# A change to a kernel

A Trainium2 kernel in raw Bass. Each change is traced through the code before it is run; then its result is given, and at the end why.

## The inputs

The reference program's inputs, by name, type and shape:

~~~text
x: float32 [8, 256, 256]
ctx_1024: float32 [8, 256, 256]
L0_attn_Wq: float32 [256, 256]
L0_attn_Wk: float32 [256, 256]
L0_attn_Wv: float32 [256, 256]
L0_attn_conv_q: float32 [256, 4]
L0_attn_conv_k: float32 [256, 4]
L0_attn_conv_v: float32 [256, 4]
L0_attn_Wb: float32 [256, 4]
L0_attn_fir_s: float32 [256, 3]
L0_attn_fir_m: float32 [256, 15]
L0_attn_fir_l: float32 [256, 64]
L0_attn_gW1: float32 [5376, 512]
L0_attn_gb1: float32 [512]
L0_attn_gW2: float32 [512, 20]
L0_attn_gb2: float32 [20]
L0_attn_log_tau: float32 [4]
L0_attn_eps_logit: float32 [4, 5]
L0_attn_norm_w: float32 [64]
L0_attn_Wo: float32 [256, 256]
L0_xattn_q_w: float32 [256, 256]
L0_xattn_q_b: float32 [256]
L0_xattn_k_w: float32 [256, 256]
L0_xattn_k_b: float32 [256]
L0_xattn_v_w: float32 [256, 256]
L0_xattn_v_b: float32 [256]
L0_xattn_o_w: float32 [256, 256]
L0_xattn_o_b: float32 [256]
L0_ffn_gate_w: float32 [256, 8]
L0_ffn_exp_gate: float32 [8, 256, 352]
L0_ffn_exp_up: float32 [8, 256, 352]
L0_ffn_exp_down: float32 [8, 352, 256]
L0_ffn_sh_gate: float32 [2, 256, 352]
L0_ffn_sh_up: float32 [2, 256, 352]
L0_ffn_sh_down: float32 [2, 352, 256]
~~~

## The kernel

This version passes the check below. Parts that the changes do not touch are left out, as marked.

~~~python
from collections import namedtuple
from contextlib import ExitStack
import concourse.bass as bass
from concourse import mybir
F32 = mybir.dt.float32
U32 = mybir.dt.uint32
I32 = mybir.dt.int32
F32R = mybir.dt.float32r
ALU = mybir.AluOpType
ACT = mybir.ActivationFunctionType
AX = mybir.AxisListType
P = 128
B, T, D = 8, 256, 256
KT = D // P
TT = T // P
H, DH = 4, 64
HL = P // DH
NP = TT * H
CH = 32
NCH = P // CH
TAPS = 4
FIRS = (3, 15, 64)
NF = len(FIRS)
NPATH = NF + 2
NS = 4
HF = 2 * D
BLK = 64
NBLK = T // BLK
XH, XD = 16, 16
XG = XH // NCH
NE, NSH, FF = 8, 2, 352
FT = [(0, 128), (128, 128), (256, 96)]
TG = 512
NTOK = B * T
STRIDE = NTOK + P
# ... lines 36 to 44 left out
        self.handle, self.base, self.made = handle, base, 0
    def up(self, n=1):
        self.made += n
        return self.handle, n
# ... lines 49 to 51 left out
    def wait_ge(self, signal, n):
        value = signal.base + n
        if n > 0 and self.known.get(signal.handle.num, 0) < value:
            self.known[signal.handle.num] = value
            self.eng.wait_ge(signal.handle, value)
# ... lines 57 to 62 left out
class Program:
    def __init__(self, nc, ctx):
        self.nc, self.ctx = nc, ctx
        self.pe, self.act, self.dve, self.pool, self.sp = (
            Eng(e) for e in (nc.tensor, nc.scalar, nc.vector, nc.gpsimd, nc.sync))
# ... lines 68 to 77 left out
    def signals(self, phase, names, pairs=""):
        made = [self.counter() for _ in names.split()] + [[self.counter(), self.counter()] for _ in pairs.split()]
        return namedtuple(phase, names.split() + pairs.split())(*made)
# ... lines 81 to 93 left out
def interleave(parts):
    parts = list(parts)
    while parts:
        parts = [g for g in parts if next(g, STOP) is not STOP]
def weave(stages, n, before={}, beside={}):
    for s in range(n + len(stages) - 1):
        if s in before:
            before[s]()
        parts = [stage(s - k) for k, stage in enumerate(stages) if 0 <= s - k < n]
        interleave(parts + [beside[s]] if s in beside else parts)
# ... lines 104 to 108 left out
def idle(b):
# ... lines 110 to 116 left out
HS = [slice(0, DH), slice(DH, P)]
# ... lines 118 to 120 left out
    G, pool = pg.nc.gpsimd, pg.pool
    sb = env.sb
    s = pg.signals("Constants", "mask")
    env.constant = s.mask
    env.ident = sb("ident", [P, P])
    env.causal = sb("causal", [P, P])
    env.exponent = sb("exponent", [P, 2, 40])
    env.extra_row = sb("extra_row", [P, NCH])
# ... lines 129 to 131 left out
    G.affine_select(out=env.ident[:], in_=env.ident[:], compare_op=ALU.not_equal, fill=1.0, base=0, pattern=[[-1, P]],
                    channel_multiplier=1).then_inc(*pool.tick(s.mask))
# ... lines 134 to 136 left out
    G.affine_select(out=env.causal[:], in_=env.causal[:], compare_op=ALU.is_ge, fill=0.0, base=0, pattern=[[1, P]],
                    channel_multiplier=-1).then_inc(*pool.tick(s.mask))
# ... lines 139 to 144 left out
    G.affine_select(out=env.extra_row[:], in_=env.extra_row[:], compare_op=ALU.not_equal, fill=1.0, base=-XD,
                    pattern=[[-CH, NCH]], channel_multiplier=1).then_inc(*pool.tick(s.mask))
def place_counts(env):
    sb = env.sb
    env.expert_no = sb("expert_no", [P, NE])
    env.row_no = sb("row_no", [P, TT])
    env.block_no = sb("block_no", [P, NB])
    env.ones = sb("ones", [P, P])
def make_counts(pg, env):
    G, pool = pg.nc.gpsimd, pg.pool
    s = pg.signals("Counts", "made")
    env.counted = s.made
# ... lines 157 to 162 left out
    for e in range(NE):
        pool.in_turn()
        G.memset(env.expert_no[:, e:e + 1], float(e)).then_inc(*pool.tick(s.made))
SL = CH
HANK_DMAS = 13
NG = B * NP * NCH // P
PAIRS = SL // NCH // 2
SLICES = D // SL
# ... lines 171 to 185 stand in the diff
        def top(n, shape, dt=F32):
            return mem.enter_context(nc.sbuf_tensor(n, shape, dt, side="right"))
        ps, ident = env.ps, env.ident
        win = top("win", [P, KT, B * NBLK, P])
        W = views(top("weights", [P, 3 * KT * D]), 0, KT * D, "p (k d) -> p k d", 3, k=KT)
        n_rows, n_raw, n_tok, n_x = NPATH * HF, 3 * KT * (TAPS - 1 + T), TT * 3 * D, TT * D
        n_conv, n_kt, n_sq, n_diag = 3 * KT * T, KT * TT * P, 2 * TT * D, NP * CH
        n_stage, n_inv, n_filters = NF * BLK * CH, NG * CH * CH, KT * NF * P
        room0 = sb("room0", [P, n_stage])
        rows = views(room0, 0, n_rows, "p (n c) -> p n c", 2, n=NPATH)
        sums = views(room0, 2 * n_rows, HF, "p c -> p c", 2)
        room1 = sb("room1", [P, n_raw + 2 * n_tok + 3 * n_x])
        raw = views(room1, 0, n_raw, "p (j c t) -> p j c t", j=3, c=KT)
        tok = views(room1, n_raw, n_tok, "p (t j d) -> p t j d", 2, t=TT, j=3)
        xin = views(room1, n_raw + 2 * n_tok, n_x, "p (t d) -> p t d", 2, t=TT)
        xT = views(room1, n_raw + 2 * n_tok + 2 * n_x, n_x, "p (k t) -> p k t", k=KT)
        stage = [views(r, 0, n_stage, "p (f t c) -> p f t c", f=NF, t=BLK) for r in (room0, room1)]
        room2 = sb("room2", [P, 2 * n_inv])
        conv = views(room2, 0, n_conv, "p (j c t) -> p j c t", j=3, c=KT)
        kT = views(room2, n_conv, n_kt, "p (c t n) -> p c t n", c=KT, t=TT)
        sq = views(room2, n_inv, n_sq, "p (j t d) -> p j t d", j=2, t=TT)
        diag = views(room2, n_inv + n_sq, n_diag, "p (n j) -> p n j", 2, n=NP)
        small = n_inv + n_sq + 2 * n_diag
        ss, rn = views(room2, small, 2 * NP, "p n -> p n", 2)
        taps = views(room2, small + 4 * NP, 3 * KT * TAPS, "p (j k i) -> p j k i", j=3, k=KT)
# ... lines 211 to 221 stand in the diff
        pool.in_turn()
        G.memset(wpad[:].rearrange("p k f n -> p (k f n)"), 0.0).then_inc(*pool.tick(s.wpad_zero))
        V.memset(raw, 0.0).then_inc(*s.raw_zero.up())
        for i, (lo, hi) in enumerate(((1.0 / DH, 1.0 / DH), (1.0 / DH, 1.0))):
            V.memset(sel[i][:], 0.0).then_inc(*s.sel_zero.up())
            dve.wait_ge(s.sel_zero, i + 1)
# ... lines 228 to 274 left out
        def sp_late_hank(sl):
            sp.wait_ge(s.fir_made, PAIRS * (sl - RING + 1))
            interleave([sp_hank(pg, env, sl)])
# ... lines 278 to 433 left out
        def dve_project(b):
# ... lines 435 to 437 left out
            for j in range(3):
                dve.wait_ge(s.raw_copied, 3 * b + j + 1)
                for tap in range(1, TAPS):
                    for c in range(KT):
                        done = 18 * b + 6 * j + 2 * (tap - 1) + c
# ... lines 443 to 458 left out
        def dve_normalise(b):
# ... lines 460 to 484 left out
        def pool_normalise(b):
            pool.wait_ge(s.ss, b + 1)
            pool.wait_ge(s.tok, 2 * b)
            pool.in_turn()
            G.tensor_scalar(rn[:], ss[:], 1.0, 1e-6, ALU.mult, ALU.add).then_inc(*pool.tick(s.rn_step))
            pool.wait_ge(s.rn_step, 2 * b + 1)
            pool.in_turn()
            G.tensor_tensor(rn[:], rn[:], env.exponent[:, 0, 0:2 * NP], ALU.pow).then_inc(*pool.tick(s.rn_step))
# ... lines 493 to 538 stand in the diff
            pe.wait_ge(s.win_zero, 1)
            pe.wait_ge(s.win_made, B)
            pe.wait_ge(s.raw_copied, 3 * B)
            pe.wait_ge(s.sums_copied, B)
            for sl in range(SLICES):
                pe.wait_ge(env.hank_in[sl % RING], 16 * HANK_DMAS * (sl // RING + 1))
# ... lines 545 to 561 left out
        def act_fir():
            for i in range(2):
                act.wait_ge(s.sums_out[i], 16 * B)
                act.wait_ge(s.tok_out[i], 16 * B // 2)
            for sl in range(SLICES):
                for pair in range(PAIRS):
                    c0 = sl % RING * SL // NCH + pair * 2
                    act.wait_ge(s.fir_made, sl * PAIRS + pair + 1)
# ... lines 570 to 575 stand in the diff
        last = B + 1
        weave([sp_fetch, sp_project, sp_normalise], B, {2: sp_filters}, {4 + sl: sp_first_hank(sl) for sl in range(RING)})
        sp_triangles(B - 1)
# ... lines 579 to 590 stand in the diff
        n_taps = FIRS[f + count - 1]
        for k in range(0, P, 16):
            s0, s1 = max(0, P - n_taps - k - 15), min(BLK, P - k)
            if s0 < s1:
                src = bass.AP(tensor=rt.tensor, offset=((sl * NF + f) * (P + BLK) + s0 + k) * SL,
# ... lines 596 to 603 left out
    env.params = env.top("params", [P, 3 * n_x + n_s])
    q, k, v = views(env.params, 0, n_x, "p (k n) -> p k n", 3, k=KT)
    env.Wx = {"q_w": q, "k_w": k, "v_w": v, "o_w": env.top("xo_w", [P, KT, D])}
    env.Ws = {"q_w": env.top("sq_w", [P, KT, XG, P]), "k_w": views(env.params, 3 * n_x, n_s, "p (k g n) -> p k g n", k=KT, g=XG)}
    env.gate_w = env.top("gate_w", [P, KT, NE])
    env.bq, env.bk = env.top("bq", [P, XG]), env.top("bk", [P, XG])
    env.bv, env.bo = env.top("bv", [P, D]), env.top("bo", [P, D])
def place_tokens_kept(nc, env):
    n_all, n_x, base = NTOK // P * D, TT * D, -(-nc.sbuf_base // 32) * 32
    env.kept = env.sb("kept", [P, N_KEPT])
    env.x2 = views(env.kept, 0, n_all, "p (n d) -> p n d", n=NTOK // P)
    turned = views(env.kept, n_all, n_all, "p (k t) -> p k t", 2, k=KT)
    env.x2T = [nc.alloc_sbuf_tensor_at(f"x2T{part}", [P, KT, NTOK], F32R, offset=base + 4 * n_all * i)
               for i, part in ((1, "hi"), (2, "lo"))]
    env.kS = lambda b, g: turned[g // KT][:, g % KT, b * T:(b + 1) * T]
    env.xin = views(env.kept, 3 * n_all, n_x, "p (t d) -> p t d", 4, t=TT)
    tables = 3 * n_all + 4 * n_x
    env.block_expert, env.spill = views(env.kept, tables, NB, "p n -> p n", 2)
    env.weight_no, env.first_row = (nc.alloc_sbuf_tensor_at(n, [1, NB], I32, offset=base + 4 * (tables + 96 + 48 * i))
                                    for i, n in enumerate(("weight_no", "first_row")))
# ... lines 624 to 634 left out
def pool_cross_parameters(pg, env, landed, made):
    G, pool = pg.nc.gpsimd, pg.pool
# ... lines 637 to 644 left out
    G.tensor_scalar(env.bq[:], env.bq[:], float(XD) ** -0.5, 0.0, ALU.mult, ALU.add).then_inc(*pool.tick(made))
    for c in range(NCH):
        pool.in_turn()
        G.tensor_scalar(env.bk[:], env.bk[:], env.extra_row[:, c:c + 1], 0.0, ALU.add, ALU.add).then_inc(*pool.tick(made))
def phase_delta_and_gate(pg, a, env):
    nc, pe, act, dve, pool, sp = pg.nc, pg.pe, pg.act, pg.dve, pg.pool, pg.sp
    V, S, G = nc.vector, nc.scalar, nc.gpsimd
# ... lines 652 to 658 stand in the diff
    with ExitStack() as mem:
        def sb(n, shape, dt=F32):
            return mem.enter_context(nc.sbuf_tensor(n, shape, dt))
        ps, ident = env.ps, env.ident
        left = [0]
# ... lines 664 to 679 left out
        uT, u, oT = early("p (t c n) -> p t c n", n_x, 3, c=KT, t=TT)
        room = mem.enter_context(nc.sbuf_tensor("delta_room", [P, n_tok + 7 * n_x - 32], F32, side="right"))
        tok = [views(room, 0, n_tok, "p (t j d) -> p t j d", t=TT, j=3), tok1]
        cin = views(room, 0, n_x, "p (t d) -> p t d", 2, t=TT)
        cT = [views(r, at, n_x, "p (k t) -> p k t", k=KT) for r, at in ((room, 2 * n_x), (env.kept, N_KEPT - n_x))]
        y, os_ = (views(room, n_tok + i * 2 * n_x, n_x, "p (t d) -> p t d", 2, t=TT) for i in range(2))
        onT = views(room, n_tok + 4 * n_x, n_x, "p (k t) -> p k t", k=KT)
# ... lines 687 to 694 stand in the diff
        sos = [sb(f"so{i}", [P, NP]) for i in range(2)]
# ... lines 696 to 702 stand in the diff
        nw = sb("nw", [P, 1])
        gb2 = sb("gb2", [P, H * NPATH])
        lt = sb("lt", [P, H])
        eps = sb("eps", [P, H, NPATH])
        t1, t2, itau, keep = (sb(n, [P, H]) for n in ("t1", "t2", "itau", "keep"))
        paths = [sb(f"paths{i}", [P, NPATH, TT, D]) for i in range(3)]
# ... lines 709 to 715 stand in the diff
        def pool_clear():
            pool.wait_ge(fir.fir_made, (RING + 1) * PAIRS)
            for t in g0:
                pool.in_turn()
                G.memset(flat(t[:]), 0.0).then_inc(*pool.tick(s.cleared))
            pool.wait_ge(fir.fir_made, SLICES * PAIRS)
            pool.in_turn()
            G.memset(flat(sbd[:]), 0.0).then_inc(*pool.tick(s.cleared))
            for w in env.Ws.values():
                pool.in_turn()
                G.memset(w[:].rearrange("p k g n -> p (k g n)"), 0.0).then_inc(*pool.tick(s.cleared))
            for w in (env.bq, env.bk):
                pool.in_turn()
                G.memset(w[:], 0.0).then_inc(*pool.tick(s.cleared))
        def sp_first():
# ... lines 731 to 752 stand in the diff
            for h in range(HL):
                nc.sync.dma_start(nw[HS[h], :], a["norm_w"].rearrange("(d o) -> d o", o=1)).then_inc(*s.gate_in.up(16))
            nc.sync.dma_start(gb2[:], a["gb2"].partition_broadcast(P)).then_inc(*s.gate_in.up(16))
            nc.sync.dma_start(lt[:], a["log_tau"].partition_broadcast(P)).then_inc(*s.gate_in.up(16))
            nc.sync.dma_start(flat(eps[:]), a["eps_logit"].rearrange("h n -> (h n)").partition_broadcast(P)).then_inc(*s.gate_in.up(16))
# ... lines 758 to 787 left out
        def pe_await():
            pe.wait_ge(s.gate_in, GATE_IN)
            pe.wait_ge(s.param, PARAM)
        def dve_await():
# ... lines 792 to 804 stand in the diff
            inverses = env.t_dram[:, b // BG, b % BG * CH:(b % BG + 1) * CH]
            for c in range(NCH):
                q = slice(c * CH, (c + 1) * CH)
                nc.sync.dma_start(g0[i][q, :, q], inverses[0].rearrange("(n c) i j -> c i n j", c=NCH)[c]).then_inc(*s.g0_in[i].up(16))
            nc.sync.dma_start(x0[i][:], inverses[1].rearrange("(n c) i j -> (c i) n j", c=NCH)).then_inc(*s.x0_in[i].up(16))
        def sp_invert(b):
# ... lines 811 to 817 stand in the diff
            return t.rearrange("p (q h) j -> p h q j", h=HL)
        def turned(bank, src):
            for c in range(KT):
                for t in range(TT):
                    m = nc.tensor.transpose(ps[:, bank, (c * TT + t) * P:(c * TT + t + 1) * P], src[:, t, c * P:(c + 1) * P], ident[:])
            return m
        def pe_invert(b):
# ... lines 825 to 884 left out
            for n in range(NP):
                q, half = n // HL, HS[n % HL]
# ... lines 887 to 926 left out
        def dve_invert(b):
            i = b % 2
            if b == 0:
                dve_keys(0)
            yield
            dve.wait_ge(s.k_turned, b + 1)
            dve.wait_ge(s.l_made, b)
            V.tensor_copy(kT[:].rearrange("p c t n -> p (c t n)"), ps[:, 0, :]).then_inc(*s.kT.up())
            yield
            yield
            dve.wait_ge(s.q_turned, b + 1)
            dve.wait_ge(s.o_made, b - 1)
            V.tensor_copy(qT[i][:].rearrange("p c t n -> p (c t n)"), ps[:, 2, :]).then_inc(*s.qT.up())
            yield
            dve.wait_ge(s.u1_made, b - 1)
            V.tensor_tensor(heads(vb[i][:]), heads(tok[i][:, :, 2, :]), beta_of(b), ALU.mult).then_inc(*s.vb.up())
            yield
            dve.wait_ge(s.l_made, b + 1)
            for h in range(HL):
                V.tensor_tensor(by_head(lT[i][:])[:, h], ps[:, 1 + h, :].rearrange("p (q j) -> p q j", j=P),
                                env.causal[:].unsqueeze(1).broadcast_to([P, NP // HL, P]), ALU.mult).then_inc(*s.lT.up())
            yield
            yield
            dve.wait_ge(s.gw1_made, b + 1)
            for lo in LOW:
                V.tensor_copy(g0[i][lo:lo + CH, :, lo + CH:lo + 2 * CH],
                              ps[lo:lo + CH, 1, 0:NP * CH].rearrange("p (n j) -> p n j", j=CH)).then_inc(*s.gw.up())
            yield
            yield
            dve.wait_ge(s.gw2_made, b + 1)
            for h, bank in enumerate((3, 0)):
                V.tensor_copy(by_head(g0[i][:])[HS[0], h, :, HS[1]],
                              ps[HS[0], bank, 0:NP // HL * DH].rearrange("p (q j) -> p q j", j=DH)).then_inc(*s.gw.up())
            if b + 1 < B:
                dve_keys(b + 1)
            yield
# ... lines 963 to 968 stand in the diff
                    nc.sync.dma_start(paths[i][:, f, t, :].rearrange("p (k c) -> p k c", c=CH),
                                      env.fir_dram[f].rearrange("k (n p) c -> p n k c", p=P)[:, b * TT + t]).then_inc(*fir_in[i].up(16))
            nc.sync.dma_start(paths[i][:, NPATH - 1], env.tok_dram[b].rearrange("p (t j d) -> p t j d", t=TT, j=3)[:, :, 2]).then_inc(
# ... lines 972 to 1035 left out
        def act_states(b):
# ... lines 1037 to 1049 left out
            S.copy(flat(u[:, 1]), ps[:, 5, 0:KT * P]).then_inc(*s.u.up())
            yield
            act.wait_ge(s.o_made, b + 1)
            act.wait_ge(s.path_turned, b)
            S.copy(oT[:].rearrange("p t c n -> p (t c n)"), ps[:, 4, :]).then_inc(*s.oT.up())
# ... lines 1055 to 1060 stand in the diff
        def dve_states(b):
            i = b % 2
            yield
            dve.wait_ge(s.u0_made, b + 1)
# ... lines 1065 to 1078 left out
        def sp_statistics(b):
            i = b % 2
            sp.wait_ge(s.gx_turned, b - 1)
            nc.sync.dma_start(x_gate[i][:], batch(a["x"], b)).then_inc(*s.x_gate_in[i].up(16))
            yield
        def act_statistics(b):
            i = b % 3
            yield
# ... lines 1087 to 1123 stand in the diff
            i = b % 2
            sp.wait_ge(s.y_add, b - 1)
            nc.sync.dma_start(x_res[i][:], batch(a["x"], b)).then_inc(*s.x_res_in[i].up(16))
            yield
        def pe_gate(b):
            i = b % 2
            pe.wait_ge(s.x_gate_in[i], 16 * (b // 2 + 1))
            pe.wait_ge(s.lgT, b)
            pe.wait_ge(s.stat, 6 * b + 6)
            pe.wait_ge(s.norm, 2 * b + 2)
            for c in range(KT):
                for t in range(TT):
                    m = nc.tensor.transpose(ps[:, 6, (c * TT + t) * P:(c * TT + t + 1) * P], x_gate[i][:, t, c * P:(c + 1) * P], ident[:])
# ... lines 1137 to 1151 stand in the diff
                    yield
            pe.wait_ge(s.gelu, 4 * b + 4)
            pe.wait_ge(s.onT, b)
            for c in range(HF // P):
                m = nc.tensor.matmul(ps[0:H * NPATH, 6, 0:T], gw2[:, c, :], hid[:, c, :], start=(c == 0), stop=(c == HF // P - 1))
            m.then_inc(*s.lg_made.up())
# ... lines 1158 to 1160 left out
            for t in range(TT):
                m = nc.tensor.transpose(ps[:, 7, t * H * NPATH:(t + 1) * H * NPATH], lgT[:, t * P:(t + 1) * P],
                                        ident[0:H * NPATH, 0:H * NPATH])
            m.then_inc(*s.lg_turned.up())
            yield
        def act_gate(b):
            act.wait_ge(s.gx_turned, b + 1)
# ... lines 1168 to 1174 stand in the diff
                act.wait_ge(s.hid_made, 2 * b + c // 2 + 1)
                S.activation(hid[:, c, :], ps[:, 6 + c // 2, (c % 2) * T:(c % 2 + 1) * T], ACT.Gelu,
                             bias=gb1[:, c:c + 1]).then_inc(*s.gelu.up())
                if c % 2:
                    yield
            act.wait_ge(s.lg_made, b + 1)
# ... lines 1181 to 1345 left out
        def sp_context(*batches):
            for b in batches:
                sp.wait_ge(s.s_made, B - 1)
                sp.wait_ge(s.vb, B - 1)
                sp.wait_ge(kv.c_turned, b - 1)
                nc.sync.dma_start(cin[b % 2][:], batch(a["ctx"], b)).then_inc(*kv.c_in[b % 2].up(16))
            yield
# ... lines 1353 to 1357 left out
        def sp_last():
            sp_x1()
            yield from sp_context(6, 7)
# ... lines 1361 to 1392 left out
        def act_keys(b):
            act.wait_ge(s.cross_made, CROSS_MADE)
            for half, name in enumerate((f"K{b}", f"k{b}")):
                act.wait_ge(kv.k_made, 2 * b + half + 1)
                for g in range(2):
                    m = S.activation(env.kS(b, 2 * half + g), kv_bank(name)[:, g * T:(g + 1) * T], ACT.Identity,
                                     bias=env.bk[:, 2 * half + g:2 * half + g + 1])
                m.then_inc(*kv_copied(name).up())
        def dve_values(b):
# ... lines 1402 to 1407 stand in the diff
                    piece(b)
                yield
        C, K = pe_context, pe_keys_values
        pe_beside = {10: rounds({0: ((C, 0), (C, 1)), 1: ((K, 0),), 2: ((C, 2),), 4: ((K, 1), (C, 3)), 5: ((K, 2), (C, 4))}),
                     11: rounds({0: ((K, 3),), 2: ((C, 5),), 3: ((K, 4), (C, 6)), 4: ((K, 5), (C, 7)), 5: ((K, 6), (K, 7))})}
# ... lines 1413 to 1422 stand in the diff
        weave([pe_invert, pe_states, idle, pe_gate, pe_project_out], B, {3: pe_await}, pe_beside)
        weave([act_invert, act_states, act_statistics, act_gate, act_project_out], B, {2: act_parameters}, act_beside)
        weave([dve_invert, dve_states, dve_statistics, dve_gate, dve_project_out], B, {2: dve_parameters, 3: dve_await}, dve_beside)
        pool_clear()
# ... lines 1427 to 1430 left out
    pg.leave([x for name, x in env.projected._asdict().items() if name not in env.done])
# ... lines 1432 to 1435 left out
    env.raw, env.rawd = sb("w_raw", [P, 2, KT, FF]), sb("wd_raw", [P, len(FT), D])
    env.w = [sb(f"w{part}", [P, 2, KT, FF], F32R) for part in ("hi", "lo")]
    env.wd = [sb(f"wd{part}", [P, len(FT), D], F32R) for part in ("hi", "lo")]
# ... lines 1439 to 1441 left out
    nc, sp, s = pg.nc, pg.sp, env.weights
# ... lines 1443 to 1456 left out
    G, pool, s = pg.nc.gpsimd, pg.pool, env.weights
# ... lines 1458 to 1470 left out
    env.cross_room = room = env.sb("cross_room", [P, 2 * NCH * TT * T + 3 * XG * T + 2 * TT * XH * CH + TT * XG * P + KT * T])
    *env.sg, h0, h1 = views(room, 0, TG, "p n -> p n", 4)
    env.h = [h0, h1]
    env.hT = [[nc.alloc_sbuf_tensor_at(f"hT{part}{i}", [P, len(FT), TG], F32R, offset=base + 4 * (4 * TG + (2 * i + k) * n_hT))
               for k, part in enumerate(("hi", "lo"))] for i in range(2)]
    spare = 4 * TG + 4 * n_hT
    env.wdr = [views(r, at, n_down, "p (e n) -> p e n", e=NE) for r, at in
               ((env.params, 0), (room, spare), (env.kept, 3 * NTOK // P * D))]
    env.tables = room[:, spare + n_down:]
def phase_cross(pg, a, env):
    nc, pe, act, dve, pool, sp = pg.nc, pg.pe, pg.act, pg.dve, pg.pool, pg.sp
    V, S, G = nc.vector, nc.scalar, nc.gpsimd
# ... lines 1483 to 1488 left out
    x_in, shared = [*env.kv.x_in0, *env.kv.x_in1], [*s.shared0, s.shared1[0]]
    with ExitStack() as mem:
        def sb(n, shape, dt=F32):
            return mem.enter_context(nc.sbuf_tensor(n, shape, dt))
        ps, ident = env.ps, env.ident
        Wx, Ws, gate_w, bq, bk, bv, bo = env.Wx, env.Ws, env.gate_w, env.bq, env.bk, env.bv, env.bo
        xin, kS = env.xin, env.kS
        room, at = env.cross_room, 0
# ... lines 1497 to 1503 left out
        xT = views(room, at + TT * XG * P, KT * T, "p (k t) -> p k t", k=KT)
# ... lines 1505 to 1510 left out
        lgT = env.params[0:NE, NE * D:NE * D + T]
# ... lines 1512 to 1728 left out
                m = nc.tensor.matmul(bank("lgT", b)[0:NE, 0:T], gate_w[:, k, :], onT[:, k, :], start=(k == 0), stop=(k == 1))
# ... lines 1730 to 1763 left out
        def dve_output(b):
            i = b % 2
            for t in range(TT):
                dve.wait_ge(s.oT_turned, 2 * b + t + 1)
                src = head_pairs(bank(f"o{t}", b))
# ... lines 1769 to 1897 left out
        def sp_last():
            sp.wait_ge(s.pv_made, XG * B)
            sp.wait_ge(s.ex, SLOTS * B)
            sp.wait_ge(s.mx_turned, 2 * B)
            sp.wait_ge(s.blank_out, s.blank_out.made)
            sp_routed_down(0)
            sp_routed_down(1)
            copied(sp, "y", B - 1)
            sp_routed_down(2)
# ... lines 1907 to 1915 left out
        def beside(units, tables=None):
# ... lines 1917 to 1939 left out
    env.rows_out = rows_out
def place_tokens(pg, env, s):
    V, dve = pg.nc.vector, pg.dve
    n_t, at = NTOK // P, [0]
# ... lines 1944 to 1948 left out
    last = at[0]
    past = take(NB * NE, "p (b e) -> p b e", e=NE)
    at[0] = last
# ... lines 1952 to 1962 left out
        step(V.scalar_tensor_tensor(out=count, in0=no[:], scalar=-float(STRIDE), in1=full, op0=ALU.mult, op1=ALU.add))
# ... lines 1964 to 1976 left out
        step(V.scalar_tensor_tensor(out=first_f, in0=env.block_expert, scalar=float(STRIDE), in1=least, op0=ALU.mult, op1=ALU.add))
# ... lines 1978 to 1989 left out
class Shared:
    def __init__(self, pg, env, s, e):
        self.pg, self.env, self.s, self.e = pg, env, s, e
# ... lines 1993 to 1995 left out
    def result(self, down):
        tg, half = down
        bank = 4 if self.e == 0 else 4 + 2 * (tg % 2) + half
        return tg, half, (self.e * NG_X + tg) * 2 + half, bank, 1 if self.e == 0 else 4
    def pe(self, tokens=None):
        nc, pe, env, s, e = self.pg.nc, self.pg.pe, self.env, self.s, self.e
        ps, w, wd, sw = env.ps, env.w, env.wd, env.weights
        for up, down in units():
# ... lines 2004 to 2017 left out
            if down:
                tg, half, d, bank, others = self.result(down)
# ... lines 2020 to 2031 left out
        S, act, env, s, e = self.pg.nc.scalar, self.pg.act, self.env, self.s, self.e
        for up, down in units():
# ... lines 2034 to 2043 left out
    def dve(self, tokens=None, finish=None):
        V, dve, env, s, e = self.pg.nc.vector, self.pg.dve, self.env, self.s, self.e
        finishing = []
        for up, down in units():
# ... lines 2048 to 2054 left out
            if down:
                tg, half, d, bank, others = self.result(down)
# ... lines 2057 to 2073 left out
    def pool(self, at=None):
        G, pool, env, s = self.pg.nc.gpsimd, self.pg.pool, self.env, self.s
        for k, (up, down) in enumerate(units()):
# ... lines 2077 to 2086 left out
    for _ in program:
        pass
def phase_experts(pg, a, env):
    nc, pe, act, dve, pool, sp = pg.nc, pg.pe, pg.act, pg.dve, pg.pool, pg.sp
    V, S, G = nc.vector, nc.scalar, nc.gpsimd
    s, y_out = env.experts, [pg.unused() for _ in range(4)]
    ps, ident, acc, wr, wdr = env.ps, env.ident, env.x2, env.wr, env.wdr
    out = a["out"].rearrange("b (t p) d -> p (b t) d", p=P)
    with ExitStack() as inner:
        def sb(n, shape, dt=F32):
            return inner.enter_context(nc.sbuf_tensor(n, shape, dt))
# ... lines 2098 to 2105 left out
        x_in = [*s.x_in0, *s.x_in1]
        units_up = (NTOK // TG) * len(FT)
        for rows in env.rows_out:
# ... lines 2109 to 2117 left out
        def sp_blocks():
            for j in range(NB):
# ... lines 2120 to 2123 left out
                row = nc.sync.value_load(env.first_row[0:1, j:j + 1], min_val=0, max_val=NE * STRIDE)
# ... lines 2125 to 2223 left out
    with ExitStack() as inner:
        def sb(n, shape, dt=F32):
            return inner.enter_context(nc.sbuf_tensor(n, shape, dt))
# ... lines 2227 to 2236 left out
        for rows in y_out:
            sp.wait_ge(rows, rows.made)
        def sp_results():
            for n in range(B):
                sp.wait_ge(s.added, 2 * (n - 3))
                for k in range(2):
                    rows = env.y2_dram[k * NTOK + n * T:k * NTOK + (n + 1) * T]
# ... lines 2244 to 2287 left out
def decoder_program(nc, a, plan):
    with ExitStack() as ctx:
        pg = Program(nc, ctx)
        env = Env()
        env.sb = lambda n, shape, dt=F32: ctx.enter_context(nc.sbuf_tensor(n, shape, dt))
        env.ps = ctx.enter_context(nc.psum_tensor("ps", [P, 8, 512], F32))
        env.tok_dram = nc.dram_tensor("tok_dram", [B, P, TT * 3 * D], F32).ap()
# ... lines 2295 to 2300 stand in the diff
        env.rt_dram = nc.dram_tensor("rt_dram", [SLICES, NF, P + BLK, SL], F32).ap()
        env.fir_out, env.hank_zero, env.hank_in = pg.counter(), pg.counter(), [pg.counter() for _ in range(RING)]
        make_constants(pg, env)
        with ExitStack() as mem:
            env.hank = [mem.enter_context(nc.sbuf_tensor(f"hank{i}", [P, NF, BLK, SL], F32)) for i in range(RING)]
            phase_project_invert_and_fir(pg, a, env)
        env.top = lambda n, shape, dt=F32: ctx.enter_context(nc.sbuf_tensor(n, shape, dt, side="right"))
        env.xs_dram = nc.dram_tensor("xs_dram", [NE * STRIDE + P, XW], F32).ap()
        place_cross_parameters(env)
        env.done = ("wpad_zero", "wpad", "sel_zero", "sel_made", "filters_turned", "filters_copied", "xT_turned", "xT_copied",
                    "beta_made", "tanh", "first", "mac", "silu")
# ... lines 2312 to 2317 left out
        env.y2_dram = nc.dram_tensor("y2_dram", [NROWS, D], F32).ap()
# ... lines 2319 to 2335 left out
def kernel(**inputs):
# ... lines 2337 to 2346 left out
    _, plan = build({})
# ... lines 2348 to 2351 left out
~~~

## The check

Each version is built for the chip and then run in the instruction-level simulator with its race detector on. The run must end, and the outputs must be finite and agree with the reference within bounds. A version can fail by a data race, a semaphore race, a deadlock, NaN or inf, wrong values, a read of memory that it has not written, or a refusal by the build. The simulator fills memory that was never written with NaN and refuses most reads of bytes that still belong to an earlier tile.

## Change 1, to the kernel above

~~~diff
--- before.py
+++ after.py
@@ -171,15 +171,17 @@
 RING = P // SL
 BG = B // NG
 ROW = 24
+ST_ROWS = 2 * NPATH * H + 2 * 2 * H
+GATE_ROWS, HALVES = ST_ROWS + 2 * NF * SLICES, 2 * NF
 def views(room, at, size, pattern, count=1, **sizes):
     made = [room[:, at + i * size:at + (i + 1) * size].rearrange(pattern, **sizes) for i in range(count)]
     return made if count > 1 else made[0]
 def phase_project_invert_and_fir(pg, a, env):
     nc, pe, act, dve, pool, sp = pg.nc, pg.pe, pg.act, pg.dve, pg.pool, pg.sp
     V, S, G = nc.vector, nc.scalar, nc.gpsimd
-    s = pg.signals("Project", "weights wpad_zero wpad raw_zero sel_zero sel_made filters_turned filters_copied filters_out xT_turned xT_copied raw_made raw_copied beta_made tanh beta first mac silu "
-                   "sums_made sums_copied conv_turned sq v_copied ss rn_step tok kT_turned kT_copied a_made diag win_zero win_made fir_made stage_copied",
-                   "x_in rows_in sums_out tok_out diag_out am_in inv_set inv_step turned inv_out")
+    s = pg.signals("Project", "weights inv_set halves_out wpad_zero wpad raw_zero sel_zero sel_made filters_turned filters_copied filters_out xT_turned xT_copied raw_made raw_copied beta_made tanh beta first mac silu "
+                   "inv_step turned halved sums_made sums_copied conv_turned sq v_copied ss rn_step tok kT_turned kT_copied a_made diag win_zero win_made fir_made stage_copied",
+                   "x_in rows_in sums_out tok_out diag_out am_in inv_out")
     with ExitStack() as mem:
         def sb(n, shape, dt=F32):
             return mem.enter_context(nc.sbuf_tensor(n, shape, dt))
@@ -211,11 +213,12 @@
         wb = views(room2, small + 4 * NP + 3 * KT * TAPS, KT * H, "p (k h) -> p k h", k=KT)
         sel = views(room2, small + 4 * NP + 3 * KT * TAPS + KT * H, NPATH * CH, "p (n m) -> p n m", 2, n=NPATH)
         inv = views(room2, 0, n_inv, "p (g i j) -> p g i j", g=NG, i=CH)
-        tmp = views(room2, n_inv, CH * CH, "p (i j) -> p i j", i=CH)
+        tmp = views(room2, n_inv, n_inv, "p (g i j) -> p g i j", g=NG, i=CH)
         room3 = sb("room3", [P, n_inv])
         filters = views(room3, 0, n_filters, "p (k r f c) -> p k r f c", k=KT, r=RING, f=NF)
         wpad = views(room3, n_filters, n_filters, "p (k f n) -> p k f n", k=KT, f=NF)
         am = views(room3, 0, n_inv, "p (g i j) -> p g i j", g=NG, i=CH)
+        env.halves = views(env.hank[2].rearrange("p f s c -> p (f s c)"), 3 * BLK * SL // 4, HALVES * BLK, "p (k f t) -> p k f t", k=2, f=NF)
         no_taps = env.hank[0][0:BLK, 0, 0:SLICES * NF, :]
         gw1_rows = a["gW1"][D:, :].rearrange("(n g p) c -> p g n c", n=NPATH, p=P)
         w1s_rows = env.w1s_dram.rearrange("(s n h) c -> s n h c", n=NPATH, h=H)
@@ -493,46 +496,70 @@
             yield
         def sp_inverses(g):
             for k, src in ((1, inv), (0, am)):
-                if k:
-                    sp.wait_ge(s.inv_step[g], 2 * (CH - 1))
-                else:
-                    sp.wait_ge(s.turned[g], 1)
+                sp.wait_ge(*((s.turned, 1) if k == 0 else (s.inv_step, ROWS_DONE)))
                 nc.sync.dma_start(env.t_dram[k, g].rearrange("p i j -> p (i j)"),
                                   src[:, g].rearrange("p i j -> p (i j)")).then_inc(*s.inv_out[g].up(16))
-        def sp_stage(c):
-            sp.wait_ge(s.stage_copied, (c + 1) * RING * PAIRS)
+        def act_stage(c):
+            act.wait_ge(s.stage_copied, (c + 1) * RING * PAIRS)
             for f in range(NF):
-                nc.sync.dma_start(env.fir_dram[f, c * NCH:(c + 1) * NCH].rearrange("q (n t) d -> (q n) (t d)", t=BLK),
-                                  stage[c][:, f].rearrange("p t d -> p (t d)")).then_inc(*env.fir_out.up(16))
-        def dve_invert(g):
-            x, am_ = inv[:, g], am[:, g]
+                nc.scalar.dma_start(env.fir_dram[f, c * NCH:(c + 1) * NCH].rearrange("q (n t) d -> (q n) (t d)", t=BLK),
+                                    stage[c][:, f].rearrange("p t d -> p (t d)")).then_inc(*env.fir_out.up(16))
+        ALONE = 12
+        ROWS_DONE = 2 * (2 * ALONE + CH - 1 - ALONE)
+        def dve_row(g, n, j):
+            gs, below, left, shape = slice(g, g + n), slice(j + 1, CH), slice(0, j + 1), [P, n, CH - 1 - j, j + 1]
+            x, t, done = inv[:, gs, below, left], tmp[:, 0:n, below, left], s.inv_step.made
+            dve.wait_ge(s.inv_step, done)
+            V.tensor_tensor(t, am[:, gs, below, j:j + 1].broadcast_to(shape), inv[:, gs, j:j + 1, left].broadcast_to(shape),
+                            ALU.mult).then_inc(*s.inv_step.up())
+            dve.wait_ge(s.inv_step, done + 1)
+            V.tensor_tensor(x, x, t, ALU.subtract).then_inc(*s.inv_step.up())
+        def dve_invert():
             yield
             yield
             dve.wait_ge(s.conv_turned, 3 * B)
             dve.wait_ge(s.ss, B)
-            if g:
-                dve.wait_ge(s.a_made, B)
-            V.memset(x.rearrange("p i j -> p (i j)"), 0.0).then_inc(*s.inv_set[g].up())
-            dve.wait_ge(s.inv_set[g], 1)
-            V.memset(x.rearrange("p i j -> p (i j)")[:, 0:CH * CH:CH + 1], 1.0).then_inc(*s.inv_set[g].up())
-            dve.wait_ge(s.inv_set[g], 2)
-            dve.wait_ge(s.am_in[g], 16 * BG)
-            for j in range(CH - 1):
-                below, left = slice(j + 1, CH), slice(0, j + 1)
-                shape = [P, CH - 1 - j, j + 1]
-                dve.wait_ge(s.inv_step[g], 2 * j)
-                V.tensor_tensor(tmp[:, below, left], am_[:, below, j:j + 1].broadcast_to(shape),
-                                x[:, j:j + 1, left].broadcast_to(shape), ALU.mult).then_inc(*s.inv_step[g].up())
-                dve.wait_ge(s.inv_step[g], 2 * j + 1)
-                V.tensor_tensor(x[:, below, left], x[:, below, left], tmp[:, below, left], ALU.subtract).then_inc(*s.inv_step[g].up())
-                if j % 4 == 3:
-                    yield
-                if j == 11:
-                    for _ in range(4):
+            x = inv[:, 0].rearrange("p i j -> p (i j)")
+            V.memset(x, 0.0).then_inc(*s.inv_set.up())
+            dve.wait_ge(s.inv_set, 1)
+            V.memset(x[:, 0:CH * CH:CH + 1], 1.0).then_inc(*s.inv_set.up())
+            dve.wait_ge(s.inv_set, 2)
+            dve.wait_ge(s.am_in[0], 16 * BG)
+            for j in range(ALONE):
+                dve_row(0, 1, j)
+                if j == 3:
+                    for _ in range(6):
                         yield
-            dve.wait_ge(s.inv_step[g], 2 * (CH - 1))
-            V.tensor_copy(am_, x.rearrange("p i j -> p j i")).then_inc(*s.turned[g].up())
-            yield
+            dve.wait_ge(s.a_made, B)
+            x = inv[:, 1].rearrange("p i j -> p (i j)")
+            V.memset(x, 0.0).then_inc(*s.inv_set.up())
+            dve.wait_ge(s.inv_set, 3)
+            V.memset(x[:, 0:CH * CH:CH + 1], 1.0).then_inc(*s.inv_set.up())
+            dve.wait_ge(s.inv_set, 4)
+            dve.wait_ge(s.am_in[1], 16 * BG)
+            for j in range(ALONE):
+                dve_row(1, 1, j)
+            for i in range(2):
+                dve.wait_ge(s.diag_out[i], 16 * B // 2)
+            dve.wait_ge(s.first, 6 * B)
+            dve.wait_ge(s.beta_made, B)
+            dve.wait_ge(s.sums_made, B)
+            for j in range(ALONE, CH - 1):
+                dve_row(0, NG, j)
+            dve.wait_ge(s.inv_step, ROWS_DONE)
+            for g in range(NG):
+                m = V.tensor_copy(am[:, g], inv[:, g].rearrange("p i j -> p j i"))
+            m.then_inc(*s.turned.up())
+            yield
+        def dve_halves(c, k, f):
+            dve.wait_ge(s.stage_copied, (c + 1) * RING * PAIRS)
+            dve.wait_ge(s.fir_made, (SLICES - 1) * PAIRS)
+            dve.wait_ge(s.halves_out, 16 * c)
+            V.tensor_reduce(env.halves[:, k, f], stage[c][:, f], AX.X, ALU.add, apply_absolute_value=bool(k)).then_inc(*s.halved.up())
+        def sp_halves(c):
+            sp.wait_ge(s.halved, (c + 1) * HALVES)
+            nc.sync.dma_start(env.halves_dram.rearrange("s f (c q) (n t) -> c (q n) s f t", q=NCH, t=BLK)[c],
+                              env.halves).then_inc(*s.halves_out.up(16))
         def pe_fir():
             yield
             yield
@@ -570,6 +597,8 @@
                     S.copy(stage[sl // RING].rearrange("p f t c -> p c f t")[:, c0:c0 + 2, :, ::-1],
                            ps[:, sl % 2 * PAIRS + pair, 0:2 * NF * BLK].rearrange("p (c f t) -> p c f t", c=2, f=NF)
                            ).then_inc(*s.stage_copied.up())
+                if sl % RING == RING - 1:
+                    act_stage(sl // RING)
         def pool_win_zero():
             pool.in_turn()
             G.memset(win[HS[0]].rearrange("p c (b n) w -> p (c b) n w", n=NBLK)[:, :, 0, :], 0.0).then_inc(*pool.tick(s.win_zero))
@@ -579,12 +608,13 @@
         weave([idle, pe_project, pe_normalise], B, {2: pe_filters}, {last: pe_fir()})
         weave([idle, act_project, act_normalise], B, {2: act_filters})
         act_fir()
-        weave([idle, dve_project, dve_normalise], B, beside={last: dve_invert(0)})
-        interleave([dve_invert(1)])
+        weave([idle, dve_project, dve_normalise], B, beside={last: dve_invert()})
+        for n in range(HALVES):
+            dve_halves(0, n // NF, n % NF)
         pool_win_zero()
         pool_hank_zero()
         weave([idle, idle, pool_normalise], B)
-    env.sp_inverses, env.sp_late_hank, env.sp_stage, env.projected = sp_inverses, sp_late_hank, sp_stage, s
+    env.sp_inverses, env.sp_late_hank, env.sp_halves, env.dve_halves, env.projected = sp_inverses, sp_late_hank, sp_halves, dve_halves, s
 def sp_hank(pg, env, sl, at_a_time=HANK_DMAS):
     nc, rt, begun = pg.nc, env.rt_dram, 0
     for f, count in ((2, 1), (0, 2)):
@@ -652,7 +682,7 @@
     s = pg.signals(
         "Delta", "gate_in cross_in cross_made tau_log eps_exp param kb k_turned kb_turned q_turned kT kbT qT a_made am l_made "
         "lT z1_made z gw1_made gw x1_turned x1 z2_made gw2_made vb u0_made w_made wTn uT u0_turned u s_made sbd u1_made u1_turned "
-        "cleared o_made oT path_turned dl sq stat norm gx_turned gxT st_turned stT hid_made gelu lg_made lgT lg_turned gate_step ex "
+        "cleared rows_in o_made oT path_turned dl sq stat norm gx_turned gxT st_turned stT hid_made gelu lg_made lgT lg_turned gate_step ex "
         "osq rms on on_turned onT y_made y_add bn rstd applied fir_in0 fir_in1 fir_in2",
         "tok_in g0_in x0_in x_gate_in x_res_in x1_out")
     fir_in, kv = [s.fir_in0, s.fir_in1, s.fir_in2], env.kv
@@ -687,8 +717,8 @@
         x_gate = [sb(f"dx_gate{i}", [P, TT, D]) for i in range(2)]
         x_res = [sb(f"dx_res{i}", [P, TT, D]) for i in range(2)]
         xT = sb("dxT", [P, KT, T])
-        st = sb("st", [P, TT, NS, NPATH, H])
-        stT = sb("stT", [80, T])
+        st = sb("st", [P, TT, ST_ROWS])
+        stT = mem.enter_context(nc.sbuf_tensor("stT", [P, NTOK], F32, side="right"))
         hid = sb("hid", [P, HF // P, T])
         lgT = sb("lgT", [H * NPATH, T])
         lg = sb("lg", [P, TT, H, NPATH])
@@ -696,7 +726,7 @@
         sm, sd = sb("sm", [P, TT * H]), sb("sd", [P, TT * H])
         bn, mv = sb("bn", [P, TT, 6]), sb("mv", [P, TT, 2])
         w1x = sb("w1x", [P, KT, HF])
-        w1s = sb("w1s", [NS * NPATH * H, HF])
+        w1s = sb("w1s", [GATE_ROWS, HF])
         gw2 = sb("gw2", [P, HF // P, H * NPATH])
         gb1 = sb("gb1", [P, HF // P])
         wo = sb("wo", [P, KT, D])
@@ -709,7 +739,7 @@
         sqs = sb("sqs", [P, NPATH, TT, D])
         big = sb("big", [P, NPATH, TT, D])
         fir, FIR_OUT = env.projected, 16 * KT * NF
-        GATE_IN, PARAM = 16 * 10, 9
+        GATE_IN, PARAM = 16 * 17, 9
         WEIGHED, SUMMED, GATE = 14, 17, 18
         dve.wait_ge(fir.fir_made, (RING + 1) * PAIRS)
         pe.wait_ge(fir.stage_copied, SLICES * PAIRS)
@@ -731,22 +761,30 @@
             for i in range(2):
                 sp.wait_ge(fir.tok_out[i], 16 * B // 2)
                 sp.wait_ge(fir.sums_out[i], 16 * B)
-            env.sp_late_hank(RING)
-            env.sp_late_hank(RING + 1)
+            for sl in range(RING, SLICES):
+                env.sp_late_hank(sl)
+            sp.wait_ge(fir.fir_made, (RING + 1) * PAIRS)
+            for b in range(2):
+                sp_token_rows(b)
             env.sp_inverses(0)
-            env.sp_late_hank(RING + 2)
-            sp_tokens(0)
-            env.sp_late_hank(RING + 3)
-            sp_tokens(1)
-            env.sp_stage(0)
+            for b in range(2):
+                sp_token_inverses(b)
+            sp_parameters()
             env.sp_inverses(1)
-            sp_parameters()
-            env.sp_stage(1)
+            env.sp_halves(0)
+        def half_row(k, half):
+            return ST_ROWS + (2 * k + half) * NF * H
         def sp_parameters():
             sp.wait_ge(fir.fir_made, SLICES * PAIRS)
-            for w, src in ((w1x, a["gW1"][0:D, :].rearrange("(k p) n -> p k n", p=P)), (w1s, env.w1s_dram),
+            for w, src in ((w1x, a["gW1"][0:D, :].rearrange("(k p) n -> p k n", p=P)),
                            (gw2, a["gW2"].rearrange("(k p) n -> p k n", p=P))):
                 nc.sync.dma_start(w[:], src).then_inc(*s.gate_in.up(16))
+            by_stat, n_h = env.w1s_dram.rearrange("(s r) c -> s r c", s=NS), NPATH * H
+            for row, src in ((0, by_stat[1]), (n_h, by_stat[3]), (2 * n_h, by_stat[0][NF * H:]), (ST_ROWS - 2 * H, by_stat[2][NF * H:])):
+                nc.sync.dma_start(w1s[row:row + src.shape[0]], src).then_inc(*s.gate_in.up(16))
+            for k in range(2):
+                for half in range(2):
+                    nc.sync.dma_start(w1s[half_row(k, half):half_row(k, half) + NF * H], by_stat[2 * k][0:NF * H]).then_inc(*s.gate_in.up(16))
             nc.sync.dma_start(gb1[:], a["gb1"].rearrange("(k p) -> p k", p=P),
                               allow_slow_non_contiguous=True).then_inc(*s.gate_in.up(16))
             nc.sync.dma_start(wo[:], a["Wo"].rearrange("(k p) n -> p k n", p=P)).then_inc(*s.gate_in.up(16))
@@ -792,13 +830,15 @@
             dve.wait_ge(s.param, PARAM)
         def beta_of(b):
             return env.beta[:, b, :].rearrange("p (t h) -> p t h", t=TT).unsqueeze(3).broadcast_to([P, TT, H, DH])
-        def sp_tokens(b):
+        def sp_token_rows(b):
             i = b % 2
             sp.wait_ge(s.s_made, b - 1)
             sp.wait_ge(s.vb, b - 1)
             if b == 0:
                 sp.wait_ge(fir.raw_made, 3 * B)
             nc.sync.dma_start(tok[i][:].rearrange("p t j d -> p (t j d)"), env.tok_dram[b]).then_inc(*s.tok_in[i].up(16))
+        def sp_token_inverses(b):
+            i = b % 2
             sp.wait_ge(s.u1_made, b - 1)
             sp.wait_ge(s.cleared, i + 1)
             sp.wait_ge(fir.inv_out[b // BG], 32)
@@ -811,7 +851,8 @@
             for _ in range(4):
                 yield
             if 0 < b < B - 1:
-                sp_tokens(b + 1)
+                sp_token_rows(b + 1)
+                sp_token_inverses(b + 1)
             yield
         LOW = (0, 2 * CH)
         def by_head(t):
@@ -963,6 +1004,7 @@
         def sp_states(b):
             i = b % 3
             sp.wait_ge(env.fir_out, FIR_OUT)
+            sp.wait_ge(fir.halved, HALVES)
             sp.wait_ge(s.gate_step, GATE * (b - 3) + WEIGHED)
             for f in range(NF):
                 for t in range(TT):
@@ -1055,6 +1097,7 @@
             yield
             yield
             act.wait_ge(s.gate_step, GATE * (b - 3) + WEIGHED)
+            act.wait_ge(fir.halved, HALVES)
             act.wait_ge(s.path_turned, b + 1)
             S.copy(paths[b % 3][:, NF].rearrange("p t d -> p (t d)"), ps[:, 5, :]).then_inc(*s.dl.up())
             yield
@@ -1087,37 +1130,42 @@
             act.wait_ge(env.fir_out, FIR_OUT)
             act.wait_ge(fir_in[i], 112 * (b // 3 + 1))
             act.wait_ge(s.dl, b + 1)
-            act.wait_ge(s.stat, 6 * (b - 1) + 3)
+            act.wait_ge(s.stat, 6 * (b - 1) + 4)
+            act.wait_ge(fir.halved, 2 * HALVES)
             S.activation(sqs[:].rearrange("p n t d -> p (n t d)"), paths[i][:].rearrange("p n t d -> p (n t d)"),
                          ACT.Square).then_inc(*s.sq.up())
             yield
         def dve_statistics(b):
             i = b % 3
-            def stat(k, t, src, **kw):
-                V.tensor_reduce(st[:, t, k], src[:, :, t, :].rearrange("p n (h d) -> p n h d", h=H), AX.X, ALU.add,
+            def squares(t):
+                V.tensor_reduce(st[:, t, 0:NPATH * H].rearrange("p (n h) -> p n h", h=H),
+                                sqs[:, :, t, :].rearrange("p n (h d) -> p n h d", h=H), AX.X, ALU.add).then_inc(*s.stat.up())
+            def sums(t, at, **kw):
+                V.tensor_reduce(st[:, t, at:at + 2 * H].rearrange("p (n h) -> p n h", h=H),
+                                paths[i][:, NF:NPATH, t, :].rearrange("p n (h d) -> p n h d", h=H), AX.X, ALU.add,
                                 **kw).then_inc(*s.stat.up())
             yield
             dve.wait_ge(fir_in[i], 112 * (b // 3 + 1))
             dve.wait_ge(s.dl, b + 1)
             dve.wait_ge(s.st_turned, b)
-            stat(0, 0, paths[i])
+            for t in range(TT):
+                sums(t, 2 * NPATH * H)
             yield
             dve.wait_ge(s.sq, b + 1)
-            stat(1, 0, sqs)
-            stat(1, 1, sqs)
-            stat(0, 1, paths[i])
-            yield
-            stat(2, 0, paths[i], apply_absolute_value=True)
-            yield
-            stat(2, 1, paths[i], apply_absolute_value=True)
+            for t in range(TT):
+                squares(t)
+            yield
+            sums(0, ST_ROWS - 2 * H, apply_absolute_value=True)
+            yield
+            sums(1, ST_ROWS - 2 * H, apply_absolute_value=True)
             yield
         def pool_statistics(b):
             yield
             yield
             for t in range(TT):
-                pool.wait_ge(s.stat, 6 * b + 2 + t)
+                pool.wait_ge(s.stat, 6 * b + 3 + t)
                 pool.in_turn()
-                G.tensor_tensor(st[:, t, 3].rearrange("p n h -> p (n h)"), st[:, t, 1].rearrange("p n h -> p (n h)"),
+                G.tensor_tensor(st[:, t, NPATH * H:2 * NPATH * H], st[:, t, 0:NPATH * H],
                                 env.exponent[:, 1, 0:NPATH * H], ALU.pow).then_inc(*pool.tick(s.norm))
                 yield
         def sp_gate(b):
@@ -1137,15 +1185,16 @@
             m.then_inc(*s.gx_turned.up())
             pe.wait_ge(s.gate_step, GATE * (b - 1) + 1)
             for t in range(TT):
-                m = nc.tensor.transpose(ps[0:80, 7, t * P:(t + 1) * P], st[:, t].rearrange("p s n h -> p (s n h)"), ident[:])
+                m = nc.tensor.transpose(ps[0:ST_ROWS, 7, t * P:(t + 1) * P], st[:, t], ident[:])
             m.then_inc(*s.st_turned.up())
             yield
             pe.wait_ge(s.gxT, b + 1)
             pe.wait_ge(s.stT, b + 1)
+            pe.wait_ge(s.rows_in, 64)
             for c in range(HF // P):
                 for k in range(KT + 1):
                     w = w1x[:, k, c * P:(c + 1) * P] if k < KT else w1s[:, c * P:(c + 1) * P]
-                    m = nc.tensor.matmul(ps[:, 6 + c // 2, (c % 2) * T:(c % 2 + 1) * T], w, xT[:, k, :] if k < KT else stT[:],
+                    m = nc.tensor.matmul(ps[:, 6 + c // 2, (c % 2) * T:(c % 2 + 1) * T], w, xT[:, k, :] if k < KT else stT[0:GATE_ROWS, b * T:(b + 1) * T],
                                          start=(k == 0), stop=(k == KT))
                 if c % 2:
                     m.then_inc(*s.hid_made.up())
@@ -1168,7 +1217,8 @@
             act.wait_ge(s.hid_made, 2 * b)
             S.copy(flat(xT[:]), ps[:, 6, :]).then_inc(*s.gxT.up())
             act.wait_ge(s.st_turned, b + 1)
-            S.copy(stT[:], ps[0:80, 7, 0:T]).then_inc(*s.stT.up())
+            act.wait_ge(fir.inv_out[1], 32)
+            S.copy(stT[0:ST_ROWS, b * T:(b + 1) * T], ps[0:ST_ROWS, 7, 0:T]).then_inc(*s.stT.up())
             yield
             act.wait_ge(s.lg_made, b)
             for c in range(HF // P):
@@ -1402,6 +1452,18 @@
             dve.wait_ge(kv.v_made, b + 1)
             V.tensor_tensor(env.x2[:, b * TT:(b + 1) * TT, :], kv_bank(f"v{b}").rearrange("p (t d) -> p t d", t=TT),
                             env.bv[:].unsqueeze(1).broadcast_to([P, TT, D]), ALU.add).then_inc(*kv_copied(f"v{b}").up())
+        def dve_halves(n):
+            env.dve_halves(1, n // NF, n % NF)
+        def sp_rows():
+            for _ in range(9):
+                yield
+            env.sp_halves(1)
+            sp.wait_ge(fir.halves_out, 32)
+            sp.wait_ge(fir.inv_out[1], 32)
+            for k in range(2):
+                for half, rows in enumerate(env.halves_dram[k].rearrange("f (h e) t -> f h e t", e=2).rearrange("f h e t -> e (f h) t")):
+                    nc.sync.dma_start(stT[half_row(k, half):half_row(k, half) + NF * H], rows).then_inc(*s.rows_in.up(16))
+            yield
         def rounds(of):
             for r in range(max(of) + 1):
                 for piece, b in of.get(r, ()):
@@ -1413,10 +1475,10 @@
         C, K = act_context, act_keys
         act_beside = {10: rounds({0: ((C, 0), (C, 1)), 1: ((K, 0),), 2: ((C, 2),), 4: ((K, 1), (C, 3)), 5: ((K, 2), (C, 4))}),
                       11: rounds({0: ((K, 3),), 2: ((C, 5),), 3: ((K, 4), (C, 6)), 4: ((K, 5), (C, 7)), 5: ((K, 6), (K, 7))})}
-        v = dve_values
-        dve_beside = {10: rounds({2: ((v, 0),), 8: ((v, 1),), 11: ((v, 2),)}),
+        v, h = dve_values, dve_halves
+        dve_beside = {1: rounds({1: ((h, 0),), 4: ((h, 1),), 7: ((h, 2),)}), 2: rounds({0: ((h, 3),), 2: ((h, 4),), 4: ((h, 5),)}), 10: rounds({2: ((v, 0),), 8: ((v, 1),), 11: ((v, 2),)}),
                       11: rounds({2: ((v, 3),), 4: ((v, 4),), 5: ((v, 5),), 12: ((v, 6), (v, 7))})}
-        sp_beside = {9: sp_context(0, 1), 10: sp_context(2, 3, 4), 11: sp_last()}
+        sp_beside = {2: sp_rows(), 9: sp_context(0, 1), 10: sp_context(2, 3, 4), 11: sp_last()}
         sp_first()
         weave([sp_invert, sp_states, sp_statistics, sp_gate, sp_project_out], B, {3: sp_cross, 11: lambda: interleave([sp_context(5)])},
               sp_beside)
@@ -2295,6 +2357,7 @@
         env.a_dram = nc.dram_tensor("a_dram", [B, NP, NCH, CH, CH], F32).ap()
         env.t_dram = nc.dram_tensor("t_dram", [2, NG, P, CH, CH], F32).ap()
         env.fir_dram = nc.dram_tensor("fir_dram", [NF, D // CH, NTOK, CH], F32).ap()
+        env.halves_dram = nc.dram_tensor("halves_dram", [2, NF, D // CH, NTOK], F32).ap()
         env.w1s_dram = nc.dram_tensor("w1s_dram", [NS * NPATH * H, HF], F32).ap()
         env.x1_dram = nc.dram_tensor("x1_dram", [B, T, D], F32).ap()
         env.beta = env.sb("beta", [P, B, NP])
~~~

### Trace

1. Hunks, in order.
 - Constants: `ST_ROWS` = 2·5·4+2·2·4 = 56, `GATE_ROWS` = 56+2·3·8 = 104, `HALVES` = 6. `inv_set`, `inv_step` and `turned` become single counters; `halved` and `halves_out` are new.
 - `tmp` doubles to 2048 elements of room2. `env.halves` is a 384-element view of `env.hank[2]` at element 1536.
 - `sp_inverses` waits are changed. `sp_stage` becomes `act_stage` on the scalar queue. `dve_invert` handles both groups, alone for 12 rows and then jointly. `dve_halves` and `sp_halves` are new.
 - `act_fir` issues the stage DMAs. Project weaves: one `dve_invert()`, then six `dve_halves(0, ...)`.
 - Delta: `rows_in` is added. `st` becomes [P,2,56], `stT` [P,2048] on the right, `w1s` 104 rows, `GATE_IN` 16·17.
 - `sp_first` is reordered and `sp_tokens` split. `sp_parameters` loads `w1s` in eight pieces.
 - `sp_states`, `act_states` and `act_statistics` gain waits on `fir.halved`. The statistics are rewritten. `pe_gate` and `act_gate` use slices of `stT`.
 - `sp_rows` and the delta `dve_halves` are added. `dve_beside` gains keys 1 and 2, `sp_beside` key 2. `halves_dram` is added.

2. Inverse counts. `dve_row` makes two increments: 12+12+19 = 43 rows, 86 increments. `ROWS_DONE` = 2·(24+31−12) = 86. For row j=0 of g=0, `done` is 0; for the last joint row (j=30), `done` is 84, so the subtraction waits 85 and makes 86. `inv_set` runs 1, 2, then 3, 4, matching the two memset pairs. These counts agree.

3. Does the larger `tmp` overwrite live bytes? Alone rows use `tmp[:, 0:1]`, elements 2048..3071 of room2, the old `sq`, guarded by `s.ss` ≥ B. The joint rows reach `diag`, `ss`, `taps` and `sel`. Before them stand waits on `diag_out` (both, 16·4), `first` 6·B, `beta_made` and `sums_made`. The vector reader of `rn` is in left-out lines 460-484, so that part stays open. Operands have three free dimensions in SBUF, all starting at partition 0, so no quadrant mismatch arises.

4. Does `turned` cover both copies? Only the second `V.tensor_copy` increments it. The Trainium skill's tensor-engine page calls the vector queue strict FIFO; that page does not spell out visibility of the earlier copy's write here. `act_keys` increments in the same last-only manner, which is not proof. The item stays a minor one.

5. `w1s` pieces. `by_stat` is [4,20,512]. Rows 0..19 take statistic 1, 20..39 statistic 3, 40..47 statistic 0 from row 12, and 48..55 statistic 2 from row 12. `half_row` gives 56, 68, 80, 92, each 12 rows, ending at 104. The `st` columns match: squares 0..19, pow 20..39, sums at 40, absolute sums at 48. DMA count: 2+4+4+1+1+2+3 = 17, equal to `GATE_IN`. Closed.

6. `halves_dram`. `stage[c]` partition is (q n), 4·32 = 128; `(c q) (n t)` has n = 32, t = 64, and the same partition order. The slice index is 2·head+e, so `e (f h) t` gives 12 rows in (f h) order, as `by_stat[..][0:12]` has them. `rows_in` gets four DMAs, 64, as `pe_gate` waits.

7. Is `env.halves` safe in `hank[2]`? `hank[2]` is last read for slice 6, and `dve_halves` waits `fir_made` ≥ 7·`PAIRS`. Reuse for c=1 waits `halves_out` ≥ 16. Which delta buffers lie there depends on left-out lines 664-679, so nothing is claimed about them.

8. Statistics counters. In batch b the increments of `stat` are sums t0, t1 (1, 2), squares t0, t1 (3, 4), absolute sums (5, 6). Pool waits 6b+3+t, and ACT waits 6(b−1)+4 before overwriting `sqs`; both match.

9. Do the new waits on `fir.halved` agree with emission order on DVE? By the end of the project phase DVE has emitted six `dve_halves(0, ...)`, so `halved` can reach 6. The delta's six c=1 pieces come only through `dve_beside`:
 `1: rounds({1: ((h, 0),), 4: ((h, 1),), 7: ((h, 2),)}), 2: rounds({0: ((h, 3),), 2: ((h, 4),), 4: ((h, 5),)})`.
 After weave step 1, `halved` can reach 9.

10. Step s=2 of the DVE weave. `parts` is built in stage order: `dve_invert(2)`, `dve_states(1)`, `dve_statistics(0)`, and `parts + [beside[s]]` puts the rounds last. `interleave` calls `next` on each in list order, and `rounds` yields once per r.
 - Pass 0: `dve_statistics(0)` stops at its first `yield`; the rounds emit h 3 (r=0). `halved` can reach 10.
 - Pass 1: `dve_statistics(0)` emits its waits on `fir_in` and `dl` and the two `sums`, then yields; r=1 is empty.
 - Pass 2: `dve_statistics(0)` emits `dve.wait_ge(s.sq, b + 1)`, value 1, and the `squares`; only afterwards do the rounds emit h 4 (r=2).
 - Pass 4: h 5.
 So on the DVE stream the wait for `sq` ≥ 1 precedes the 11th and 12th increments of `halved`.

11. Who raises `sq`? Only `act_statistics`: `S.activation(sqs..., ACT.Square).then_inc(*s.sq.up())`. Directly before it stands `act.wait_ge(fir.halved, 2 * HALVES)`, value 12. For b=0 no earlier activation raised `sq`. ACT therefore waits for 12 and DVE waits for `sq` = 1, while `halved` is stuck at 10.

12. Can anything break the cycle? `halved` is incremented only in the `dve_halves` closure, always by DVE. `Eng.wait_ge` skips a wait only when the engine has already waited for an equal or larger value; ACT's earlier wait was `HALVES` = 6, and `sq` was never waited on by DVE before b=0. An engine handles its stream in order, so h 4 cannot pass the wait on `sq`. The cycle holds on every schedule.

13. Could it be reached at all? Before it, `act_states` and `sp_states` need `halved` ≥ 6, which the project phase supplies. `sp_rows` waits `halved` 12 from its pass 9 at s=2, after `sp_states(1)`, so SP blocks as well but is not the cause. The `rows_in` wait in `pe_gate` then never clears.

14. Remaining places. `sp_token_rows` before `sp_inverses(0)` has `fir_made` ≥ 20. `act_stage` runs after the waits on `stage_copied`. The builder's iteration over an access pattern in `sp_rows` and `rearrange` on `env.hank[2]` cannot be settled from the printed lines. The SBUF total cannot be formed.

15. Weighing. The certain fault is the circular wait between DVE (`sq` ≥ 1 before h 4 and h 5) and ACT (`halved` ≥ 12 before the first square). Possible layout overlaps rest on hidden lines and rank below it. The forecast is a deadlock at weave step 2 of the delta phase.

Verdict before the run: it deadlocks (chance of passing: 5 in 100).

### Result

The version deadlocked.

~~~text
DeadlockException: Deadlock detected!
simulate(): machine quiescent with 26 timeline(s) still parked — deadlock:
  core 0 I-2325: parked on SemWait { wait: SyncWait { sync_type: semaphore, id: 194, ant_name: Some("sem94"), wait_mode: sem_ge_imm, wait_value: Some(2), wait_reg: None }, receive_overhead_ns: 0 }
  core 0 I-2775: parked on SemWait { wait: SyncWait { sync_type: semaphore, id: 193, ant_name: Some("sem93"), wait_mode: sem_ge_imm, wait_value: Some(3), wait_reg: None }, receive_overhead_ns: 29 }
  core 0 I-4214: parked on SemWait { wait: SyncWait { sync_type: semaphore, id: 131, ant_name: Some("sem31"), wait_mode: sem_ge_imm, wait_value: Some(12), wait_reg: None }, receive_overhead_ns: 8 }
[cut]
~~~

## Trying a fix

Steps 10 to 12 found this. Counting the names in `signals` fits sem31 = `halved` (ACT's 12), sem93 = `u` (likely PE's 3) and sem94 = `s_made` (likely SP's 2); DVE's line is cut. All six pieces must precede step 2, so key 1 takes them.

~~~diff
--- before.py
+++ after.py
@@ -1477,5 +1477,5 @@
                       11: rounds({0: ((K, 3),), 2: ((C, 5),), 3: ((K, 4), (C, 6)), 4: ((K, 5), (C, 7)), 5: ((K, 6), (K, 7))})}
         v, h = dve_values, dve_halves
-        dve_beside = {1: rounds({1: ((h, 0),), 4: ((h, 1),), 7: ((h, 2),)}), 2: rounds({0: ((h, 3),), 2: ((h, 4),), 4: ((h, 5),)}), 10: rounds({2: ((v, 0),), 8: ((v, 1),), 11: ((v, 2),)}),
+        dve_beside = {1: rounds({1: ((h, 0), (h, 1)), 4: ((h, 2), (h, 3)), 7: ((h, 4), (h, 5))}), 10: rounds({2: ((v, 0),), 8: ((v, 1),), 11: ((v, 2),)}),
                       11: rounds({2: ((v, 3),), 4: ((v, 4),), 5: ((v, 5),), 12: ((v, 6), (v, 7))})}
         sp_beside = {2: sp_rows(), 9: sp_context(0, 1), 10: sp_context(2, 3, 4), 11: sp_last()}
~~~

`weave` finishes step 1 before step 2, so `halved` can reach 12 before DVE waits for `sq`. The later pieces wait for nothing that `(h, 0)` has not waited for, and the count stays at 12. The risk is a second fault that the deadlock hid: an overlap of `stT`, `env.halves` or the statistics with buffers placed in left-out lines. The printed counts and row orders agree, so passing is likelier than not. Chance of passing: 77 in 100.

The patched version passed the check.

The run confirms that the count of 12 can now be reached; the patched version was not run on a chip. The patch cures the fault and keeps all six pieces and every wait. It gives up the spread over step 2: all six pieces now stand in step 1. "must precede step 2" is too strong: rounds 0 and 1 of step 2 also come before the `sq` wait. The engines named for sem93 and sem94 rest partly on left-out lines.

## Why change 1 failed

The rule is that a later instruction on an engine's queue cannot pass a blocked wait. The Trainium skill's PSUM page calls the vector and scalar queues strict FIFO; the order on each queue comes from the code. Before the change, `act_statistics` had no wait on `halved`, and no vector piece that it needed stood behind the wait for its own `sq`. The semaphore cycle would hang a chip too (not run).

The trace in hindsight. Steps 9 to 11 hold. Step 13 names the wait for `halved` 12 in `sp_rows`, at pass 9, as what blocks SP. In pass 4 of step 2 `sp_invert(2)` calls `sp_token_rows(3)`, whose wait for `s_made` 2 stands earlier in SP's stream; the message's sem94 with value 2 fits it, so SP likely stops there. Step 12's "only" is too narrow: `wait_ge` also skips a wait whose `n` is not positive, which touches neither wait of the cycle. Steps 9 to 12 decided it.

The run reached the simulator, so step 14's build doubts about the views are settled for the builder. Steps 3, 7 and 14 left layout and space open because of left-out lines; the patched version leaves that layout as it was, and the check found no fault there. Step 4's minor doubt, one increment after two copies, also stands in the patched version and raised nothing there; that settles nothing for a chip.

To carry over. When a wait on a count is added and the increments stand in another engine's stream, list that stream's order. Check that no increment needed comes after a wait that only the guarded instruction, or one behind it on its engine, can satisfy, directly or through another engine.
